# A change to a kernel

A Trainium2 kernel in raw Bass. Each change is traced through the code before it is run; then its result is given, and at the end why.

## The inputs

From the reference program:

~~~python
kernel_name = 'mk_gnn_resnorm_d4_gnn_r16_0c8bf1'
~~~

The reference program's inputs, by name, type and shape:

~~~text
x: float32 [6250, 256]
src: int32 [106250]
dst: int32 [106250]
edge_weight: float32 [106250]
L0_gnn_weight: float32 [256, 256]
L0_gnn_attn_l: float32 [4, 64]
L0_gnn_attn_r: float32 [4, 64]
L1_gnn_W: float32 [256, 256]
L2_gnn_W1: float32 [256, 256]
L2_gnn_b1: float32 [256]
L2_gnn_W2: float32 [256, 256]
L2_gnn_b2: float32 [256]
L3_gnn_W: float32 [256, 256]
~~~

## The kernel

This version passes the check below. Parts that the changes do not touch are left out, as marked.

~~~python
from contextlib import ExitStack
import concourse.bass as bass
from concourse import mybir
F32 = mybir.dt.float32
BF16 = mybir.dt.bfloat16
I32 = mybir.dt.int32
U32 = mybir.dt.uint32
U16 = mybir.dt.uint16
ALU = mybir.AluOpType
ACT = mybir.ActivationFunctionType
AX = mybir.AxisListType
N, D, E = 6250, 256, 106250
P = 128
NBK = 49
LAST = N - (NBK - 1) * P
EC = 831
ETAIL = E - (P - 1) * EC
NCH = E // P + NBK + 1
KC = 896
# ... lines 20 to 26 stand in the diff
class Queues:
    def __init__(self, sems):
        self.sem = sems
        self.n = {e: 0 for e in sems}
        self.dma_n = {}
        self.seen = {e: {} for e in list(sems) + ["sync"]}
        self.code = {e: [] for e in list(sems) + ["sync"]}
    def _waits(self, eng, waits):
        out = []
        for sem, val in waits:
            if self.seen[eng].get(sem, 0) < val:
                self.seen[eng][sem] = val
                out.append((sem, val))
        return out
    def op(self, eng, fn, *waits):
        self.n[eng] += 1
        self.code[eng].append((self._waits(eng, waits), fn, self.sem[eng], 1))
        return (self.sem[eng], self.n[eng])
    def dma(self, eng, fn, sem, *waits):
        self.dma_n[sem] = self.dma_n.get(sem, 0) + 16
        self.code[eng].append((self._waits(eng, waits), fn, sem, 16))
        return (sem, self.dma_n[sem])
    def plain(self, eng, fn, *waits):
        self.code[eng].append((self._waits(eng, waits), fn, None, 0))
    def branch(self, engines, inner, flag, *waits):
        for name in engines:
            def fn(eng, name=name):
# ... lines 54 to 61 stand in the diff
            if sem is not None:
                ins.then_inc(sem, by)
def program(nc, a, out):
    dr = lambda n, s, d=F32: nc.dram_tensor(n, s, d, kind="Internal").ap()
    T0, T1, T2, T3, T4 = (dr("T0", (N, 260)), dr("T1", (N + 1, D)), dr("T2", (N + 1, D)),
# ... lines 67 to 70 left out
    BKD, BKS = dr("BKD", (1, KC), I32), dr("BKS", (1, KC), I32)
    with ExitStack() as ctx:
        sb = lambda n, s, d=F32: ctx.enter_context(nc.sbuf_tensor(n, s, d))
        sem = lambda n: ctx.enter_context(nc.semaphore(n))
        X = sb("X", [P, NBK, D])
        ACC = sb("ACC", [P, NBK, AW])
        iot = sb("iot", [P, P])
        pid = sb("pid", [P, 1])
        ident = sb("ident", [P, P])
# ... lines 80 to 83 left out
        iok = sb("iok", [P, KC], F16)
        W0 = sb("W0", [P, 2, AW])
        W1, W2, W3, W4r = (sb(f"Wt{i}", [P, 2, D]) for i in range(4))
        W4 = W0
        b1, b2 = (sb(f"bc{i}", [P, D]) for i in range(2))
        hb = [sb(f"hb{i}", [P, D]) for i in range(3)]
        atl, atr, wtmp = hb
        keyi = [sb(f"keyi{i}", [P, EC], I32) for i in range(2)]
# ... lines 92 to 96 left out
        sc = [sb(f"sc{i}", [P, KC]) for i in range(2)]
        ti, tj = (t_[:, 0:EC].bitcast(I32) for t_ in sc)
        rk = sb("rk", [P, KC])
        cnt = sb("cnt", [P, NBK])
        s49 = [sb(f"s49{i}", [P, NBK]) for i in range(5)]
        i49 = [sb(f"i49{i}", [P, NBK], I32) for i in range(2)]
        bks7, bkst = sb("bks7", [P, 7]), sb("bkst", [P, 7])
# ... lines 104 to 110 stand in the diff
        row = sb("row", [1, KC], I32)
        flag = sb("flag", [1, 1], I32)
        srcN = sb("srcN", [P, NBK], I32)
# ... lines 114 to 119 stand in the diff
        M2 = [sb(f"M2{i}", [P, P]) for i in range(2)]
# ... lines 121 to 148 stand in the diff
                lambda t: op(V, lambda e: e.reciprocal(r[1], r[0]), root),
                lambda t: op(V, lambda e: e.tensor_tensor(r[2], r[1], r[1], ALU.mult), t),
                lambda t: op(V, lambda e: e.scalar_tensor_tensor(out=r[3], in0=src, scalar=-0.5, in1=r[2],
                                                                 op0=ALU.mult, op1=ALU.mult), t),
# ... lines 153 to 160 stand in the diff
        io = lambda t_, pat, cm: op(G_, lambda e: e.iota(t_, pat, base=0, channel_multiplier=cm,
                                                         allow_small_or_imprecise_dtypes=True))
        c_iot = io(iot[:, :], [[1, P]], 0)
# ... lines 164 to 166 left out
        c_iok = io(iok[:, :], [[1, KC]], 0)
# ... lines 168 to 187 left out
        for t_, n_, pad, z in ((LD, "dst", dlo[:, 0:PADN // P].bitcast(I32), z_p1),
                               (LS, "src", wD[:, 0:PADN // P].bitcast(I32), z_p0),
                               (LW, "edge_weight", wD[:, 0:PADN // P], z_p0)):
# ... lines 191 to 193 left out
        l_nodes = []
        for t_, n_ in ((srcN, "src"), (dstN, "dst")):
            l_nodes.append(load(t_[:, 0:48], a[n_][0:48 * P].rearrange("(b p) -> p b", p=P), slow=True))
            l_nodes.append(load(t_[0:LAST, 48:49], a[n_][48 * P:N].rearrange("(p o) -> p o", o=1), z_idx, slow=True))
        l_src = load_edges(keyi[1], a["src"], z_key[1])
        l_we = load_edges(we, a["edge_weight"], z_we)
        l_w = [load(t_[:, :, :], a[n_].rearrange("(t p) d -> p t d", p=P), eng=S)
               for t_, n_ in ((W1, "L1_gnn_W"), (W2, "L2_gnn_W1"), (W3, "L2_gnn_W2"), (W4r, "L3_gnn_W"))]
        l_b = [load(t_[:, :], a[n_].rearrange("(o d) -> o d", o=1).to_broadcast([P, D]), eng=S)
               for t_, n_ in ((b1, "L2_gnn_b1"), (b2, "L2_gnn_b2"))]
        z_rows = [load(t_[0:1, :], wD[0:1, 0:D], z_p0, eng=S) for t_ in (T1, T2, T3, T4)]
# ... lines 205 to 207 left out
        for t in range(2):
            for col, at in ((256, atr), (260, atl)):
                m_ = op(V, lambda e, t=t, at=at: e.tensor_tensor(wtmp[:, :], W0[:, t, 0:D], at[:, :], ALU.mult),
# ... lines 211 to 217 stand in the diff
            n = len(use["ph"])
            w_ph = [use["ph"][n - 2]] if n >= 2 else []
            for t in range(2):
                mt = op(T, lambda e, t=t: e.matmul(ph[:, 0:width], xt[:, t, :], Wt[:, t, 0:width],
                                                  start=t == 0, stop=t == 1), cp, *w_ph)
            use["xt"].append(mt)
            use["ph"].append(evac(ph, mt))
        def project(src_ap, Wt, width, ready, evac):
            n = len(use["pt"])
            pt, ph, xt = PT[n % 2], PH[n % 2], xT[n % 3]
            w_pt = [use["pt"][n - 2]] if n >= 2 else []
            op(T, lambda e: e.transpose(pt[:, 0:P], src_ap[:, 0:P], ident[:, :]), c_id, *ready, *w_pt)
            tr = op(T, lambda e: e.transpose(pt[:, P:2 * P], src_ap[:, P:2 * P], ident[:, :]))
# ... lines 231 to 236 stand in the diff
            return tr
        def rows_of(b):
            return LAST if b == NBK - 1 else P
        def split(key, lk, guard, op=op):
            t = op(V, lambda e: e.tensor_scalar(ti[:, :], key[:, :], 7, None, ALU.logical_shift_right), *lk, *guard)
# ... lines 242 to 248 stand in the diff
                w_ = [counts[b - 2]] if b >= 2 else []
                counts.append(op(V, lambda e, b=b: e.tensor_scalar(
                    mm[b % 2][:, :], hi[:, :], float(b), 0.0, ALU.is_equal, ALU.add, accum_out=cnt[:, b:b + 1]),
                    *key_tok, *w_, *guard))
                yield 0.5
            p1 = op(T, lambda e: e.matmul(b0[:, 0:NBK], lower[:, :], cnt[:, :], start=True, stop=True), counts[-1], c_lo, *guard)
            p2 = op(T, lambda e: e.matmul(b1_[:, 0:NBK], ones[:, :], cnt[:, :], start=True, stop=True), c_on)
            v = op(V, lambda e: e.tensor_scalar(i49[0][:, :], b1_[:, 0:NBK], 127.0, None, ALU.add), p2)
            v = op(V, lambda e: e.tensor_scalar(i49[1][:, :], i49[0][:, :], 7, None, ALU.logical_shift_right), v)
            v = op(V, lambda e: e.tensor_copy(s49[0][:, :], i49[1][:, :]), v)
            incl = op(V, lambda e: e.tensor_tensor_scan(s49[1][:, :], s49[0][:, :], zb[:, 0:NBK], 0.0, ALU.add, ALU.add), v, c_zb)
# ... lines 260 to 265 stand in the diff
                le, s49[1][:, :].unsqueeze(1).to_broadcast([P, 7, NBK]),
                kio[:, :].unsqueeze(2).to_broadcast([P, 7, NBK]), ALU.is_le), incl, c_kio)
            bt = op(V, lambda e: e.tensor_reduce(bks7[:, :], le, AX.X, ALU.add), u)
# ... lines 269 to 281 left out
        def slots(res, op=op, after=[]):
# ... lines 283 to 293 left out
        def degrees(res, bank, after, lag=1):
            groups, mms = [], []
            def products(n):
                x2, ol, oh, c0, g = groups[n]
                for i in range(g):
                    c = c0 + i
                    m_ = op(T, lambda e, ol=ol, oh=oh, i=i, c=c: e.matmul(
                        bank[:, 0:NBK], ol[:, :, i], oh[:, :, i], start=c == 0, stop=c == EC - 1), x2, *after)
                mms.append(m_)
            for n, c0 in enumerate(range(0, EC, 8)):
                g = min(8, EC - c0)
                B = big[n % 2]
                ol = B[:, 0:g * P].rearrange("p (j g) -> p j g", g=g)
                oh = B[:, 8 * P:8 * P + g * NBK].rearrange("p (j g) -> p j g", g=g)
                free = [mms[n - 2]] if n >= 2 else []
                op(V, lambda e, ol=ol, c0=c0, g=g: e.tensor_tensor(
                    ol, irep[:, :, 0:g], lof[:, c0:c0 + g].unsqueeze(1).to_broadcast([P, P, g]), ALU.is_equal),
                    *free, *after, c_rep)
                x2 = op(V, lambda e, oh=oh, c0=c0, g=g: e.tensor_tensor(
                    oh, irep[:, 0:NBK, 0:g], hi[:, c0:c0 + g].unsqueeze(1).to_broadcast([P, NBK, g]), ALU.is_equal))
                groups.append((x2, ol, oh, c0, g))
                if n >= lag:
                    products(n - lag)
                yield 0.95
            for n in range(len(groups) - lag, len(groups)):
                products(n)
            res["deg"] = mms[-1]
        def finish(gen):
            for _ in gen:
                pass
        t0_st = {}
        def t0_block(b):
# ... lines 326 to 331 left out
            project(X[:, b, :], W0, 264, [l_x[b // 6], *wa], evac)
        for b in range(T0_FIRST):
# ... lines 334 to 340 stand in the diff
        for t_, dram, i32 in ((KD, LD, 1), (KS, LS, 1), (KW, LW, 0)):
            for t in range(7):
                s_ = dma(G_, lambda e, t_=t_, dram=dram, t=t: e.indirect_dma_start(
                    t_[:, t * P:(t + 1) * P], None, dram,
                    bass.IndirectOffsetOnAxis(ap=sti[:, t:t + 1].bitcast(U32), axis=0)), s_sl, rD["starts"], *l_pad)
        deg = degrees(rD, PA[3], hk)
# ... lines 347 to 350 left out
        t0_done = [t0_st[0], t0_st[1]]
        g0 = []
# ... lines 353 to 362 stand in the diff
        v = op(V, lambda e: e.tensor_scalar(degI[:, :], degI[:, :], 1.0, None, ALU.max), v2)
        v = rsqrt_all(d1, degI[:, :], v)
        k1 = op(V, lambda e: e.tensor_tensor(d1[:, :], d1[:, :], dk[:, :], ALU.mult), v2, v)
# ... lines 366 to 370 left out
        msk = op(V, lambda e: e.tensor_tensor(v3(rk[:, :]), v3(scf[1]), bt7, ALU.is_equal), v, *rD["free"])
# ... lines 372 to 378 left out
        fl = op(V, lambda e: e.tensor_scalar(flag[:, :], PA[0][0:1, 0:1], float(E), None, ALU.is_equal), pt_)
        l_row = []
        bkl = load(BKD.rearrange("o (p t) -> (o p) t", t=7), bki[:, :], rD["bki"])
        cps = []
        for i, (src_, dst_, tk) in enumerate(((scf[0], idx[:, :], val), (scf[1], dlo[:, :], lv), (KW, wD[:, :], wv))):
            for h, (ta, tb) in enumerate(((0, 4), (4, 7))):
                bank = PA[(2 * i + h) % 3 + 1]
                g_ = [cps[2 * i + h - 3]] if 2 * i + h >= 3 else [rD["free"][1], k1]
                for t in range(ta, tb):
                    tr = op(T, lambda e, t=t, ta=ta, bank=bank, src_=src_: e.transpose(
                        bank[:, (t - ta) * P:(t - ta + 1) * P], src_[:, t * P:(t + 1) * P], ident[:, :]), tk, *g_)
# ... lines 390 to 396 stand in the diff
            small, ready, tok = [], [], {}
            def tiny():
# ... lines 399 to 413 stand in the diff
                    h["t"] = h["parts"](h.get("t"))
                small.extend([first, lambda: None, part, part, part, part, last])
# ... lines 416 to 431 stand in the diff
                if step >= NBK:
                    tiny()
                    tiny()
# ... lines 435 to 446 stand in the diff
                return do
            return [
# ... lines 449 to 457 left out
        hfree = {}
        heads = lambda t_: t_.rearrange("p (h d) -> p h d", h=4)
# ... lines 460 to 508 stand in the diff
                    cost = next(background, None)
                    if cost is None:
# ... lines 511 to 545 stand in the diff
        adr = scr[:, 2 * EC:3 * EC].bitcast(I32)
        zf = o2(V, lambda e: e.memset(scr[:, 0:2 * NCH], 0.0))
        zd = load(SLOTD.rearrange("(p k) o -> p (k o)", p=P), scr[:, 0:2 * NCH], zf, queue=fb)
        finish(slots(rF, op=o2, after=hk2))
# ... lines 550 to 568 left out
        v = o2(V, lambda e: e.tensor_copy(dlo[:, 0:NCH], dlo[:, 0:NCH].bitcast(I32)), v)
        v = o2(V, lambda e: e.tensor_scalar(idxi, idxi, 7, None, ALU.logical_shift_right), v)
# ... lines 571 to 582 stand in the diff
            f = op(V, lambda e: e.tensor_scalar(sc[0][:, 0:EC], keyi[0][:, :], 1.0, 128.0, ALU.add, ALU.mult), rS["slots"])
            f = op(V, lambda e: e.tensor_tensor(A_, sc[0][:, 0:EC], lof[:, :], ALU.add), f)
            f = op(V, lambda e: e.tensor_copy(ti, A_), f)
            yield 2.0
            f = op(V, lambda e: e.tensor_scalar(tj, ti, 1023, None, ALU.bitwise_and), f)
            f = op(V, lambda e: e.tensor_copy(B_, tj), f)
            f = op(V, lambda e: e.tensor_scalar(tj, ti, 10, None, ALU.logical_shift_right), f)
            f = op(V, lambda e: e.tensor_copy(A_, tj), f)
            yield 2.5
            f = op(V, lambda e: e.tensor_copy(ti, rk[:, 0:EC]), f)
            f = op(V, lambda e: e.tensor_scalar(tj, ti, 127, None, ALU.bitwise_and), f)
            f = op(V, lambda e: e.tensor_copy(L_, tj), f)
            yield 2.5
# ... lines 596 to 700 stand in the diff
        block.vector(lambda e: q.run("vector", e))
        block.scalar(lambda e: q.run("scalar", e))
# ... lines 703 to 718 left out
~~~

## The check

Each version is built for the chip and then run in the instruction-level simulator with its race detector on. The run must end, and the outputs must be finite and agree with the reference within bounds. A version can fail by a data race, a semaphore race, a deadlock, NaN or inf, wrong values, a read of memory that it has not written, or a refusal by the build. The simulator fills memory that was never written with NaN and refuses most reads of bytes that still belong to an earlier tile. The race detector takes semaphore waits and drains, with what follows from them, as order. Queue order serves between TensorE's matmuls and transposes, except in the row-tile case below; on another engine it does not order a compute instruction's write after an earlier compute instruction's read, whatever the distance. It also counts as data races, when nothing orders them, two engines on one PSUM bank and 32-partition quadrant, reads included; two matmuls from different row tiles of one tiling mode into one bank and quadrant; and two Pool instructions in which different Q7 cores both read or both write the same 16 partitions, the cores being counted from each operand's start partition. A wait on an engine's compute instruction covers its earlier compute instructions. Most reads of SBUF or PSUM bytes last written under another tensor's name are refused, padding included.

## Change 1, to the kernel above

~~~diff
--- before.py
+++ after.py
@@ -20,7 +20,10 @@
 PADN = (KC - E // P + 1) * P
 AW = 264
 EPS = 1e-5
-NG, NM, NA = 7, 4, 4
+NG, NM = 7, 4
+NCF, PER_BLOCK, SLACK = 860, 17.5, 2.5
+GROUPS = [0, 7, 14, 21, 28, 35, 42, 46, 49]
+GROUP_OF = [sum(b >= g for g in GROUPS[1:]) for b in range(NBK)]
 UNSLOTTED = float(127 + 128 * 1000)
 F16 = mybir.dt.float16
 T0_FIRST = 20
@@ -54,8 +57,55 @@
                 with eng.If(eng.value_load(flag, min_val=0, max_val=1) < 1):
                     inner.run(name, eng)
             self.plain(name, fn, *waits)
+    def either(self, flag, versions, keep, *waits):
+        before = (dict(self.n), dict(self.dma_n), {e: dict(v) for e, v in self.seen.items()})
+        copy_ = lambda d: {k: list(v) if isinstance(v, list) else v for k, v in d.items()}
+        kept = [copy_(d) for d in keep]
+        whole, made = self.code, []
+        for version in versions:
+            self.n, self.dma_n = dict(before[0]), dict(before[1])
+            self.seen = {e: dict(v) for e, v in before[2].items()}
+            for d, k_ in zip(keep, kept):
+                d.clear()
+                d.update(copy_(k_))
+            self.code = {e: [] for e in whole}
+            version()
+            made.append((self.n, self.dma_n, self.seen, self.code))
+        (n0, m0, e0, _), (n1, m1, e1, _) = made
+        self.n = {e: max(n0[e], n1[e]) for e in n0}
+        for n_, _, _, code in made:
+            for e in n_:
+                rest = self.n[e] - n_[e]
+                if rest:
+                    at = max(i for i, c in enumerate(code[e]) if c[2] is self.sem[e])
+                    w_, fn, sem_, by = code[e][at]
+                    code[e][at] = (w_, fn, sem_, by + rest)
+        self.dma_n = {**m0, **m1}
+        assert all(m0[s_] == m1[s_] for s_ in m0 if s_ in m1)
+        self.seen = {e: {s_: min(v, e1[e].get(s_, 0)) for s_, v in e0[e].items()} for e in e0}
+        last = {self.sem[e]: self.n[e] for e in self.n}
+        def settle(x):
+            if isinstance(x, list):
+                return [settle(y) for y in x]
+            if isinstance(x, tuple) and len(x) == 2 and x[0] in last and x[1] > before[0][by_sem[x[0]]]:
+                return (x[0], last[x[0]])
+            return x
+        by_sem = {self.sem[e]: e for e in self.n}
+        for d in keep:
+            for k_ in d:
+                d[k_] = settle(d[k_])
+        self.code = whole
+        for name in whole:
+            def fn(eng, name=name):
+                with eng.If(eng.value_load(flag, min_val=0, max_val=1) < 1):
+                    self.play(made[0][3][name], eng)
+                with eng.Else():
+                    self.play(made[1][3][name], eng)
+            self.plain(name, fn, *waits)
     def run(self, name, eng):
-        for waits, fn, sem, by in self.code[name]:
+        self.play(self.code[name], eng)
+    def play(self, code, eng):
+        for waits, fn, sem, by in code:
             for s, v in waits:
                 eng.wait_ge(s, v)
             ins = fn(eng)
@@ -104,7 +154,7 @@
         bki = sb("bki", [P, 7], I32)
         sti = sb("sti", [P, 7], I32)
         scr = sb("scr", [P, 4 * 832])
-        big = [sb(f"big{i}", [P, 8 * (P + NBK)], F16) for i in range(2)]
+        big = [sb(f"big{i}", [P, 8 * (P + NBK)], F16) for i in range(3)]
         wD = sb("wD", [P, KC])
         idx = sb("idx", [P, KC], U32)
         dlo = sb("dlo", [P, KC])
@@ -114,6 +164,8 @@
         dstN = sb("dstN", [P, NBK], I32)
         degI, degS = sb("degI", [P, NBK]), sb("degS", [P, NBK])
         d1, d2, d3, dk = (sb(f"d{i}", [P, NBK]) for i in range(4))
+        vpe = sb("vpe", [P, NBK])
+        late_, okD, okS = sb("late", [P, 1]), sb("okD", [1, 1], I32), sb("okS", [1, 1], I32)
         G = [sb(f"G{i}", [P, D + 1]) for i in range(NG)]
         M = [sb(f"M{i}", [P, P]) for i in range(NM)]
         xT = [sb(f"xT{i}", [P, 2, P]) for i in range(3)]
@@ -121,28 +173,32 @@
         st = sb("st", [P, NBK, 6])
         mv = sb("mv", [P, NBK, 2])
         rstd, nmr = sb("rstd", [P, NBK]), sb("nmr", [P, NBK])
-        rq = [sb(f"rq{i}", [P, NBK]) for i in range(4)]
+        rq, rqs = ([sb(f"{n_}{i}", [P, NBK]) for i in range(4)] for n_ in ("rq", "rqs"))
         al = sb("al", [P, NBK, 4])
         alb = sb("alb", [P, NBK, 4])
         amx = sb("amx", [P, NBK])
         tot = sb("tot", [P, 1])
-        PA = [ctx.enter_context(nc.psum_tensor(f"PA{i}", [P, 512], F32)) for i in range(NA)]
+        PA = [ctx.enter_context(nc.psum_tensor(f"PA{i}", [P, 512], F32)) for i in range(4)]
         PT = [ctx.enter_context(nc.psum_tensor(f"PT{i}", [P, 512], F32)) for i in range(2)]
         PH = [ctx.enter_context(nc.psum_tensor(f"PH{i}", [P, 512], F32)) for i in range(2)]
         q = Queues({e: sem(f"s_{e}") for e in ("vector", "scalar", "tensor", "gpsimd")})
         fb = Queues({e: sem(f"f_{e}") for e in ("vector", "scalar", "tensor", "gpsimd")})
         op, dma = q.op, q.dma
         V, S, T, G_ = "vector", "scalar", "tensor", "gpsimd"
-        s_g = [sem(f"s_g{i}") for i in range(NG)]
         s_st = [sem(f"s_st{i}") for i in range(2)]
         s_sD, s_out, s_sl = sem("s_sD"), sem("s_out"), sem("s_sl")
-        s_l0 = [sem(f"s_l0{i}") for i in range(7)]
+        s_l0 = [sem(f"s_l0{i}") for i in range(len(GROUPS) - 1)]
         ndma = [0]
+        sems_ = {}
+        def by_name(n_):
+            if n_ not in sems_:
+                sems_[n_] = sem(n_)
+            return sems_[n_]
         def load(dst, src, *waits, eng="sync", slow=False, queue=None):
             ndma[0] += 1
             return (queue or q).dma(eng, lambda e: e.dma_start(dst, src, allow_slow_non_contiguous=slow),
-                                    sem(f"s_ld{ndma[0]}"), *waits)
-        def rsqrt(dst, src, sl, tok):
+                                    by_name(f"s_ld{ndma[0]}"), *waits)
+        def rsqrt(dst, src, sl, tok, rq=rq):
             r = [t_[:, sl] for t_ in rq]
             root = op(S, lambda e: e.activation(r[0], src, ACT.Sqrt), tok)
             parts = [
@@ -153,8 +209,8 @@
                 lambda t: op(V, lambda e: e.scalar_tensor_tensor(out=dst[:, sl], in0=r[3], scalar=1.5, in1=r[1],
                                                                  op0=ALU.add, op1=ALU.mult), t)]
             return lambda t: parts.pop(0)(t)
-        def rsqrt_all(dst, src, tok):
-            part, t = rsqrt(dst, src, slice(0, NBK), tok), None
+        def rsqrt_all(dst, src, tok, rq=rq):
+            part, t = rsqrt(dst, src, slice(0, NBK), tok, rq), None
             for _ in range(4):
                 t = part(t)
             return t
@@ -211,7 +267,7 @@
                         l_w0, *l_at, *wa)
                 wa = [op(V, lambda e, t=t, col=col: e.tensor_reduce(
                     W0[:, t, col:col + 4], wtmp[:, :].rearrange("p (h d) -> p h d", h=4), AX.X, ALU.add), m_)]
-        use = {"pt": [], "ph": [], "xt": []}
+        use = {"pt": [], "ph": [], "xt": [], "tr": []}
         held = []
         def multiply():
             xt, ph, Wt, width, cp, evac = held.pop(0)
@@ -231,6 +287,7 @@
             w_xt = [use["xt"][n - 3]] if n >= 3 else []
             cp = op(S, lambda e: e.copy(xt[:, :, :].rearrange("p t n -> p (t n)"), pt[:, 0:2 * P]), tr, *w_xt)
             use["pt"].append(cp)
+            use["tr"].append(tr)
             if held:
                 multiply()
             held.append((xt, ph, Wt, width, cp, evac))
@@ -242,7 +299,7 @@
             t1 = op(V, lambda e: e.tensor_copy(hi[:, :], ti[:, :]), t)
             t2 = op(V, lambda e: e.tensor_scalar(tj[:, :], key[:, :], 127, None, ALU.bitwise_and))
             return [t1, op(V, lambda e: e.tensor_copy(lof[:, :], tj[:, :]), t2)]
-        def chunk_map(res, banks, key_tok, guard, op=op, starts=False):
+        def chunk_map(res, banks, key_tok, guard, ok, op=op, starts=False):
             b0, b1_ = banks
             counts = []
             for b in range(NBK):
@@ -260,6 +317,10 @@
             v = op(V, lambda e: e.tensor_tensor(s49[2][:, :], s49[1][:, :], s49[0][:, :], ALU.subtract), incl)
             v = op(V, lambda e: e.tensor_scalar(s49[3][:, :], s49[2][:, :], 128.0, -1.0, ALU.mult, ALU.add), v)
             res["base"] = op(V, lambda e: e.tensor_tensor(s49[4][:, :], b0[:, 0:NBK], s49[3][:, :], ALU.add), v, p1)
+            u = op(V, lambda e: e.scalar_tensor_tensor(out=cnt[:, :], in0=iot[:, 0:NBK], scalar=-PER_BLOCK, in1=s49[1][:, :],
+                                                       op0=ALU.mult, op1=ALU.add), incl, p1, p2)
+            u = op(V, lambda e: e.tensor_reduce(late_[:, :], cnt[:, :], AX.X, ALU.max), u)
+            res["ok"] = op(V, lambda e: e.tensor_scalar(ok[:, :], late_[0:1, :], PER_BLOCK + SLACK, None, ALU.is_le), u)
             yield 2.0
             le = rk[:, 0:7 * NBK].rearrange("p (t b) -> p t b", t=7)
             u = op(V, lambda e: e.tensor_tensor(
@@ -334,7 +395,7 @@
             t0_block(b)
         hk = split(keyi[0], l_dst, [])
         rD = {}
-        finish(chunk_map(rD, (PA[0], PA[1]), hk, [], starts=True))
+        finish(chunk_map(rD, (PA[0], PA[1]), hk, [], okD, starts=True))
         KD, KS = (scr[:, i * KC:(i + 1) * KC].bitcast(I32) for i in range(2))
         KW = scr[:, 2 * KC:3 * KC]
         sl = []
@@ -353,10 +414,10 @@
         for b in range(NBK):
             dma(G_, lambda e, b=b: e.indirect_dma_start(
                 ACC[:, b, 0:260], None, T0, bass.IndirectOffsetOnAxis(ap=dstN[:, b:b + 1].bitcast(U32), axis=0)),
-                s_l0[b // 7], *t0_done, *l_nodes)
+                s_l0[GROUP_OF[b]], *t0_done, *l_nodes)
             g0.append(dma(G_, lambda e, b=b: e.indirect_dma_start(
                 al[:, b, :], None, TL, bass.IndirectOffsetOnAxis(ap=srcN[:, b:b + 1].bitcast(U32), axis=0)),
-                s_l0[b // 7], *t0_done, *l_nodes))
+                s_l0[GROUP_OF[b]], *t0_done, *l_nodes))
         finish(deg)
         v = op(V, lambda e: e.tensor_copy(degI[:, :], PA[3][:, 0:NBK]), rD["deg"])
         v2 = op(V, lambda e: e.tensor_scalar(dk[:, :], degI[:, :], 0.0, None, ALU.is_gt), v)
@@ -390,7 +451,7 @@
                 dv = dst_.rearrange("p (k t) -> p t k", t=7)[:, ta:tb, :]
                 cps.append(op(V, lambda e, dv=dv, bank=bank, ta=ta, tb=tb: e.tensor_copy(
                     dv, bank[:, 0:(tb - ta) * P].rearrange("p (t k) -> p t k", k=P)), tr, *l_pad, *z_rows))
-        def transition(stages, then, more=[], before=None):
+        def transition(stages, then, before=None):
             stages = stages + [
                 lambda b, tok: op(V, lambda e: e.bn_stats(st[:, b, :], X[:, b, :]), tok),
                 lambda b, tok: op(V, lambda e: e.bn_aggr(mv[:, b, :], st[:, b, :]), tok)]
@@ -399,15 +460,15 @@
                 if small:
                     small.pop(0)()
             def normalize(g, stt):
-                s7 = slice(7 * g, 7 * g + 7)
+                sg = slice(GROUPS[g], GROUPS[g + 1])
                 h = {}
                 def first():
-                    t = op(V, lambda e: e.tensor_scalar(dk[:, s7], mv[:, s7, 1], EPS, None, ALU.add), stt, *more)
-                    h["parts"] = rsqrt(rstd, dk[:, s7], s7, t)
+                    t = op(V, lambda e: e.tensor_scalar(vpe[:, sg], mv[:, sg, 1], EPS, None, ALU.add), stt)
+                    h["parts"] = rsqrt(rstd, vpe[:, sg], sg, t)
                 def last():
-                    t = op(V, lambda e: e.scalar_tensor_tensor(out=nmr[:, s7], in0=mv[:, s7, 0], scalar=-1.0,
-                                                               in1=rstd[:, s7], op0=ALU.mult, op1=ALU.mult), h["t"])
-                    for b in range(7 * g, 7 * g + 7):
+                    t = op(V, lambda e: e.scalar_tensor_tensor(out=nmr[:, sg], in0=mv[:, sg, 0], scalar=-1.0,
+                                                               in1=rstd[:, sg], op0=ALU.mult, op1=ALU.mult), h["t"])
+                    for b in range(GROUPS[g], GROUPS[g + 1]):
                         ready.append((b, op(S, lambda e, b=b: e.activation(
                             X[:, b, :], X[:, b, :], ACT.Identity, bias=nmr[:, b:b + 1], scale=rstd[:, b:b + 1]), t)))
                 def part():
@@ -416,16 +477,20 @@
             done_ = 0
             step = 0
             while done_ < NBK:
-                if before is not None and step % 7 == 0 and step < NBK:
-                    small.extend(before(step // 7 + 1))
+                if before is not None:
+                    for g in range(len(GROUPS) - 1):
+                        if step == before[1](g):
+                            small.extend(before[0](g))
                 for j in reversed(range(len(stages))):
                     b = step - j
                     if 0 <= b < NBK:
+                        yield min(step, NBK - 1)
                         tok[b] = stages[j](b, tok.get(b))
                         tiny()
-                        if j == len(stages) - 1 and b % 7 == 6:
-                            normalize(b // 7, tok[b])
+                        if j == len(stages) - 1 and b + 1 in GROUPS:
+                            normalize(GROUP_OF[b], tok[b])
                 if ready:
+                    yield min(step, NBK - 1)
                     then(*ready.pop(0))
                     done_ += 1
                 tiny()
@@ -435,12 +500,11 @@
                 step += 1
         soft = {}
         def softmax(g):
-            if g >= 7:
-                return []
-            s7 = slice(7 * g, 7 * g + 7)
+            s7 = slice(GROUPS[g], GROUPS[g + 1])
+            n7 = GROUPS[g + 1] - GROUPS[g]
             A_, B_ = al[:, s7, :], alb[:, s7, :]
-            bc = lambda t_: t_[:, s7].unsqueeze(2).to_broadcast([P, 7, 4])
-            h = {"t": g0[7 * g + 6]}
+            bc = lambda t_: t_[:, s7].unsqueeze(2).to_broadcast([P, n7, 4])
+            h = {"t": g0[GROUPS[g + 1] - 1]}
             def nxt(eng, fn):
                 def do():
                     h["t"] = soft[g] = op(eng, fn, h["t"])
@@ -460,49 +524,68 @@
         mix = [
             lambda b, tok: op(V, lambda e: e.tensor_tensor(
                 heads(ACC[:, b, 0:D]), heads(ACC[:, b, 0:D]), alb[:, b, :].unsqueeze(2).to_broadcast([P, 4, 64]),
-                ALU.mult), soft[b // 7]),
+                ALU.mult), soft[GROUP_OF[b]]),
             lambda b, tok: op(V, lambda e: e.tensor_reduce(
                 hb[b % 3][:, 0:64], ACC[:, b, 0:D].rearrange("p (h d) -> p d h", h=4), AX.X, ALU.add), tok,
                 *([hfree[b - 3]] if b >= 3 else []))]
+        zeroed = {}
+        def clear(b):
+            if b + 1 in GROUPS:
+                sg = slice(GROUPS[GROUP_OF[b]], b + 1)
+                zeroed[0] = op(V, lambda e: e.memset(ACC[:, sg, 0:D + 1], 0.0), hfree[b])
         def spread(b, tok):
             hfree[b] = op(V, lambda e: e.tensor_tensor(
                 heads(X[:, b, :]), heads(X[:, b, :]), hb[b % 3][:, 0:64].unsqueeze(1).to_broadcast([P, 4, 64]), ALU.add),
                 tok, xt0)
+            clear(b)
             return hfree[b]
         regs = {}
         hist = {"gfree": [], "mfree": [], "afree": []}
-        def aggregate(table, weighted, ready, width=D, background=None, share=0.0):
+        npass = [0]
+        def aggregate(table, weighted, ready, banks, width=D, background=None, share=0.0, chunks=NCH, units=None):
             gs, ms, mm_, adds = [], [], [], []
             credit = 0.0
+            na = len(banks)
+            s_g = [by_name(f"s_g{npass[0]}_{chunks}_{i}") for i in range(NG)]
+            need = None if units is None else next(units)
             def add(k):
                 if k % 4 == 0:
                     def ld(e, k=k):
                         h = (k // 4) % 2
                         if h not in regs:
                             regs[h] = [e.alloc_register(f"bk{h}_{i}") for i in range(4)]
-                        e.load(regs[h], row[0:1, k:k + 4])
+                        e.load(regs[h], rowt[0][0:1, k:k + 4])
                         regs["v"] = [e.snap(r_, min_val=0, max_val=AW * (NBK - 1)) for r_ in regs[h]]
                     q.plain(V, ld, *ready)
                 accf = ACC[:, :, :].rearrange("p b w -> p (b w)")
                 def fn(e, k=k):
                     o = accf[:, bass.ds(regs["v"][k % 4], width)]
-                    return e.tensor_tensor(o, o, PA[k % NA][:, 0:width], ALU.add)
+                    return e.tensor_tensor(o, o, banks[k % na][:, 0:width], ALU.add)
                 adds.append(op(V, fn, mm_[k], *adds[-1:]))
-            for k in range(NCH):
+                hist["added"] = adds[-1]
+            rowt = [row]
+            if "src" in hist:
+                rowt = [rowS]
+            idx_, dlo_ = (idxS, dloS) if "src" in hist else (idx, dlo)
+            def onehot(k):
+                mf = [mm_[k - NM]] if k >= NM else hist["mfree"]
+                if weighted:
+                    fn = lambda e, k=k: e.tensor_scalar(M[k % NM][:, :], iot[:, :], dlo_[:, k:k + 1], wD[:, k:k + 1],
+                                                        ALU.is_equal, ALU.mult)
+                else:
+                    fn = lambda e, k=k: e.tensor_scalar(M[k % NM][:, :], iot[:, :], dlo_[:, k:k + 1], None, ALU.is_equal)
+                ms.append(op(V, fn, *mf, *ready))
+            onehot(0)
+            for k in range(chunks):
                 gf = [mm_[k - NG]] if k >= NG else hist["gfree"]
                 gs.append(dma(G_, lambda e, k=k: e.indirect_dma_start(
-                    G[k % NG][:, 0:D], None, table, bass.IndirectOffsetOnAxis(ap=idx[:, k:k + 1], axis=0)),
+                    G[k % NG][:, 0:D], None, table, bass.IndirectOffsetOnAxis(ap=idx_[:, k:k + 1], axis=0)),
                     s_g[k % NG], *gf, *ready))
-                mf = [mm_[k - NM]] if k >= NM else hist["mfree"]
-                if weighted:
-                    fn = lambda e, k=k: e.tensor_scalar(M[k % NM][:, :], iot[:, :], dlo[:, k:k + 1], wD[:, k:k + 1],
-                                                        ALU.is_equal, ALU.mult)
-                else:
-                    fn = lambda e, k=k: e.tensor_scalar(M[k % NM][:, :], iot[:, :], dlo[:, k:k + 1], None, ALU.is_equal)
-                ms.append(op(V, fn, *mf, *ready))
-                af = [adds[k - NA]] if k >= NA else hist["afree"]
+                if k + 1 < chunks:
+                    onehot(k + 1)
+                af = [adds[k - na]] if k >= na else hist["afree"]
                 wc = [op(S, lambda e, k=k: e.copy(G[k % NG][:, D:D + 1], wD[:, k:k + 1]), *gf, *ready)] if width > D else []
-                mm_.append(op(T, lambda e, k=k: e.matmul(PA[k % NA][:, 0:width], M[k % NM][:, :], G[k % NG][:, 0:width],
+                mm_.append(op(T, lambda e, k=k: e.matmul(banks[k % na][:, 0:width], M[k % NM][:, :], G[k % NG][:, 0:width],
                                                          start=True, stop=True), gs[k], ms[k], *wc, *af))
                 credit += share
                 while background is not None and credit > 0:
@@ -511,35 +594,63 @@
                         background = None
                     else:
                         credit -= cost
-                if k >= 2:
-                    add(k - 2)
-            add(NCH - 2)
-            add(NCH - 1)
+                if k >= 1:
+                    add(k - 1)
+                    if need is not None and k >= PER_BLOCK * (need + 1) + SLACK:
+                        need = next(units, None)
+            add(chunks - 1)
             assert background is None
-            hist["gfree"], hist["mfree"], hist["afree"] = [mm_[-1]], [mm_[-1]], [adds[-1]]
-            return adds[-1]
-        def table_from(scale, TAB, Wt, wtok, both=True):
-            toks = []
+            hist["gfree"], hist["mfree"] = [mm_[-1]], [mm_[-1]]
+            hist["afree"] = [adds[-1]] + hist.pop("bank", [])
+            while need is not None:
+                need = next(units, None)
+        def layer(flagAP, ok, end, background=None, **kw):
+            first_load = ndma[0]
+            def version(chunks):
+                ndma[0] = first_load
+                units = end()
+                bg = background() if background is not None else None
+                if chunks == NCH:
+                    aggregate(chunks=NCH, background=bg, **kw)
+                    finish(units)
+                else:
+                    aggregate(chunks=NCF, background=bg, units=units, **kw)
+                if held:
+                    multiply()
+            q.either(flagAP, [lambda: version(NCH), lambda: version(NCF)], [use, hist, rS, tabs], ok)
+            npass[0] += 1
+        tabs = {}
+        def table_from(scale, TAB, Wt, wtok, stok, both=True, stage=False):
+            tabs["toks"] = toks = []
             def make(b, tok, src=None):
                 src = X[:, b, :] if src is None else src
+                dst = G[b % NG][:, 0:D] if stage else ACC[:, b, 0:D]
                 def evac(ph, mt):
+                    w_ = [mt, stok(b)] + ([toks[b - NG]] if stage and b >= NG else [])
                     if b % 2 and both:
-                        t = op(S, lambda e: e.activation(ACC[:, b, 0:D], ph[:, 0:D], ACT.Copy, scale=scale[:, b:b + 1]), mt)
+                        t = op(S, lambda e: e.activation(dst, ph[:, 0:D], ACT.Copy, scale=scale[:, b:b + 1]), *w_)
                     else:
-                        t = op(V, lambda e: e.tensor_scalar(ACC[:, b, 0:D], ph[:, 0:D], scale[:, b:b + 1], None, ALU.mult), mt)
+                        t = op(V, lambda e: e.tensor_scalar(dst, ph[:, 0:D], scale[:, b:b + 1], None, ALU.mult), *w_)
                     r = rows_of(b)
-                    toks.append(dma("sync", lambda e: e.dma_start(TAB[1 + b * P:1 + b * P + r, :], ACC[0:r, b, 0:D]),
-                                    s_st[b % 2], t))
+                    toks.append(dma("sync", lambda e: e.dma_start(TAB[1 + b * P:1 + b * P + r, :], dst[0:r, :]),
+                                    by_name(f"s_sg{b % NG}") if stage else s_st[b % 2], t))
                     return t
                 return project(src, Wt, D, [tok, *wtok], evac)
-            return toks, make
-        toks, then = table_from(d1, T1, W1, l_w)
+            return make
+        then = table_from(d1, T1, W1, l_w, lambda b: k1, stage=True)
         for f in softmax(0):
             f()
-        transition(mix + [spread], then, [k1], before=softmax)
+        finish(transition(mix + [spread], then, before=(softmax, lambda g: GROUPS[g - 1] if g else -1)))
         multiply()
+        toks = tabs["toks"]
+        for i in range(2):
+            for j in range(2):
+                t = op(T, lambda e, i=i, j=j: e.transpose(PT[i][:, j * P:(j + 1) * P], W4r[:, j, i * P:(i + 1) * P],
+                                                          ident[:, :]), *l_w, *use["pt"][-2:])
+            wt = op(S, lambda e, i=i: e.copy(W4[:, i, 0:D], PT[i][:, 0:D]), t)
+        use["pt"][-2:] = [wt, wt]
         o2 = fb.op
-        alld = [toks[-1], toks[-2], cps[-1], fl, k1]
+        alld = [*toks[-NG:], cps[-1], fl, k1]
         hk2 = split(keyi[0], [], [], op=o2)
         rF = {"base": rD["base"], "free": []}
         pay = scr[:, 0:2 * EC].rearrange("p (c o) -> p c o", o=2)
@@ -571,12 +682,13 @@
         fb.plain(V, lambda e: None, v)
         q.branch((V, G_, "sync"), fb, flag[0:1, 0:1], *alld)
         l_row = [load(row[:, :], BKD[:, :], bkl)]
-        zacc = op(V, lambda e: e.memset(ACC[:, :, 0:D + 1], 0.0), *toks[-2:])
         rS = {}
         def by_src():
-            hs = split(keyi[1], l_src, [zacc])
+            w_ = [*cps, k1, *l_row]
+            hs = split(keyi[1], l_src, w_)
             yield 2.0
-            yield from chunk_map(rS, (PH[0], PH[1]), hs, [zacc, use["ph"][-1], use["ph"][-2], k1])
+            bank = [PA[3][:, i * 64:(i + 1) * 64] for i in range(3)]
+            yield from chunk_map(rS, bank[:2], hs, w_, okS)
             rS["bk"] = load(BKS.rearrange("o (p t) -> (o p) t", t=7), bki[:, :], rS["bki"])
             yield from slots(rS)
             A_, B_, L_, K_ = (scr[:, i * 832:i * 832 + EC] for i in range(4))
@@ -596,105 +708,126 @@
             f = op(V, lambda e: e.tensor_scalar(tj, ti, 7, None, ALU.logical_shift_right), f)
             rS["pay"] = op(V, lambda e: e.tensor_copy(K_, tj), f)
             yield 2.0
-            yield from degrees(rS, PH[0], [rS["base"], *hs])
-            v = op(V, lambda e: e.tensor_scalar(degS[:, :], PH[0][:, 0:NBK], 1.0, None, ALU.add), rS["deg"])
-            use["ph"] += [v] * 6
-            use["pt"] += [use["pt"][-2], use["pt"][-1]] * 3
-            use["xt"] += use["xt"][-3:] * 2
-            rS["k3"] = rsqrt_all(d3, degS[:, :], v)
-        done = aggregate(T1, False, [*toks[-2:], *z_rows, *l_row, zacc], width=D + 1, background=by_src(), share=0.42)
-        w_ = op(V, lambda e: e.tensor_scalar(degI[:, :], ACC[:, :, D], 1.0, None, ALU.add), done)
-        v2 = op(V, lambda e: e.tensor_scalar(dk[:, :], degI[:, :], 0.0, None, ALU.is_gt), w_)
-        v3_ = op(V, lambda e: e.tensor_scalar(degI[:, :], degI[:, :], 1e-30, None, ALU.max), v2)
-        v3_ = rsqrt_all(d2, degI[:, :], v3_)
-        k2 = op(V, lambda e: e.tensor_tensor(d2[:, :], d2[:, :], dk[:, :], ALU.mult), v3_)
-        def add_scaled(scale, done_):
+            yield from degrees(rS, bank[2], [rS["base"], *hs])
+            v = op(V, lambda e: e.tensor_scalar(degS[:, :], bank[2][:, 0:NBK], 1.0, None, ALU.add), rS["deg"])
+            hist["bank"] = [v]
+            rS["k3"] = rsqrt_all(d3, degS[:, :], v, rqs)
+        dg = {}
+        def degree(g):
+            sg = slice(GROUPS[g], GROUPS[g + 1])
+            h = {}
+            def start():
+                h["t"] = op(V, lambda e: e.tensor_scalar(degI[:, sg], ACC[:, sg, D], 1.0, None, ALU.add), hist["added"])
+            def mask():
+                h["t"] = op(V, lambda e: e.tensor_scalar(dk[:, sg], degI[:, sg], 0.0, None, ALU.is_gt), h["t"])
+            def floor():
+                h["t"] = op(V, lambda e: e.tensor_scalar(degI[:, sg], degI[:, sg], 1e-30, None, ALU.max), h["t"])
+                h["parts"] = rsqrt(d2, degI[:, sg], sg, h["t"])
+            def part():
+                h["t"] = h["parts"](h["t"])
+            def masked():
+                dg[g] = op(V, lambda e: e.tensor_tensor(d2[:, sg], d2[:, sg], dk[:, sg], ALU.mult), h["t"])
+            return [start, mask, floor, part, part, part, part, masked]
+        def add_scaled(scale):
             return lambda b, tok: op(V, lambda e: e.scalar_tensor_tensor(
                 out=X[:, b, :], in0=ACC[:, b, 0:D], scalar=scale[:, b:b + 1], in1=X[:, b, :],
-                op0=ALU.mult, op1=ALU.add), done_)
-        toks, then = table_from(d2, T2, W2, l_w)
-        transition([add_scaled(d1, done)], then, [k2])
-        multiply()
+                op0=ALU.mult, op1=ALU.add), hist["added"])
+        def end1():
+            then = table_from(d2, T2, W2, l_w, lambda b: dg[GROUP_OF[b]])
+            yield from transition([add_scaled(d1)], then, before=(degree, lambda g: GROUPS[g + 1] - 1))
+        ready1 = [*toks[-NG:], *z_rows, *l_row, zeroed[0], *cps, k1]
+        hist["gfree"], hist["afree"] = toks[-NG:], [*cps, k1]
+        layer(okD[0:1, 0:1], rD["ok"], end1, by_src, table=T1, weighted=False, ready=ready1, banks=PA[0:3], width=D + 1,
+              share=0.43)
         def permute(piece, out_):
             pv = scr[:, piece * 832:piece * 832 + EC]
             npv = rk[:, 0:EC]
             rS["n"] = op(V, lambda e: e.tensor_scalar(npv, pv, -1.0, None, ALU.mult), rS["pay"], rS.get("p0", rS["pay"]))
             L_, K_ = (scr[:, i * 832:i * 832 + EC] for i in (2, 3))
-            oh = [big[i][:, 0:NCH] for i in range(2)]
-            ol = [big[i][:, NCH:NCH + P] for i in range(2)]
+            oh = [big[i][:, 0:NCH] for i in range(3)]
+            ol = [big[i][:, NCH:NCH + P] for i in range(3)]
             ab = M2
             rd, rl, mms = [], [], []
-            w0 = [use["pt"][-1], use["pt"][-2], rS["pay"], rS["deg"], c_iok, rS["n"]]
+            w0 = [*hist["afree"], rS["pay"], rS["deg"], c_iok, rS["n"]]
             def products(c):
-                op(T, lambda e: e.matmul(PT[0][:, 0:512], ol[c % 2], oh[c % 2][:, 0:512], start=c == 0, stop=c == EC - 1),
+                op(T, lambda e: e.matmul(PA[2][:, 0:512], ol[c % 3], oh[c % 3][:, 0:512], start=c == 0, stop=c == EC - 1),
                    rd[c], rl[c])
-                mms.append(op(T, lambda e: e.matmul(PT[1][:, 0:NCH - 512], ol[c % 2], oh[c % 2][:, 512:NCH],
+                mms.append(op(T, lambda e: e.matmul(PA[3][:, 0:NCH - 512], ol[c % 3], oh[c % 3][:, 512:NCH],
                                                     start=c == 0, stop=c == EC - 1)))
             for c in range(EC):
-                free = [mms[c - 2]] if c >= 2 else w0
-                rd.append(op(V, lambda e, c=c: e.tensor_scalar(oh[c % 2], iok[:, 0:NCH], K_[:, c:c + 1], None,
+                free = [mms[c - 3]] if c >= 3 else w0
+                rd.append(op(V, lambda e, c=c: e.tensor_scalar(oh[c % 3], iok[:, 0:NCH], K_[:, c:c + 1], None,
                                                                ALU.is_equal), *free))
                 v = op(S, lambda e, c=c: e.activation(ab[c % 2][:, :], iot[:, :], ACT.Abs, bias=L_[:, c:c + 1], scale=-1.0),
                        *(w0 if c < 2 else [rl[c - 2]]))
-                rl.append(op(S, lambda e, c=c: e.activation(ol[c % 2], ab[c % 2][:, :], ACT.Relu, bias=pv[:, c:c + 1],
+                rl.append(op(S, lambda e, c=c: e.activation(ol[c % 3], ab[c % 2][:, :], ACT.Relu, bias=pv[:, c:c + 1],
                                                             scale=npv[:, c:c + 1]), v, *free))
                 if c >= 1:
                     products(c - 1)
                 yield 1.0
             products(EC - 1)
-            e1 = op(S, lambda e: e.copy(out_[:, 0:512], PT[0][:, 0:512]), mms[-1])
-            e1 = op(S, lambda e: e.copy(out_[:, 512:NCH], PT[1][:, 0:NCH - 512]))
+            e1 = op(S, lambda e: e.copy(out_[:, 0:512], PA[2][:, 0:512]), mms[-1])
+            e1 = op(S, lambda e: e.copy(out_[:, 512:NCH], PA[3][:, 0:NCH - 512]))
             rS[f"p{piece}"] = e1
-            use["pt"] += [e1] * 6
-            use["ph"] += [use["ph"][-2], use["ph"][-1]] * 3
-            use["xt"] += use["xt"][-3:] * 2
-        done = aggregate(T2, True, [*toks[-2:], *z_rows], background=permute(0, sc[0]), share=1.0)
-        toks, then = table_from(d2, T3, W3, l_w, both=False)
-        tr, hv = [], {}
-        def hidden(b):
-            h_ = hb[b % 3]
-            v = op(V, lambda e: e.scalar_tensor_tensor(out=h_[:, :], in0=ACC[:, b, 0:D], scalar=d2[:, b:b + 1],
-                                                       in1=b1[:, :], op0=ALU.mult, op1=ALU.add),
-                   done, *l_b, *([tr[b - 3]] if b >= 3 else []))
-            hv[b] = op(S, lambda e: e.activation(h_[:, :], h_[:, :], ACT.Relu), v)
-        hidden(0)
-        hidden(1)
-        for b in range(NBK):
-            if b + 2 < NBK:
-                hidden(b + 2)
-            tr.append(then(b, hv[b], hb[b % 3][:, :]))
-        multiply()
-        done = aggregate(T3, True, [*toks[-2:], *z_rows], background=permute(1, sc[1]), share=1.0)
-        v = op(V, lambda e: e.scalar_tensor_tensor(out=rk[:, 0:NCH], in0=sc[0][:, 0:NCH], scalar=1024.0, in1=sc[1][:, 0:NCH],
-                                                   op0=ALU.mult, op1=ALU.add), rS["p0"], rS["p1"])
-        idxs = idx[:, 0:NCH].bitcast(I32)
-        v = op(V, lambda e: e.tensor_copy(idxs, rk[:, 0:NCH]), v, done)
-        v1 = op(V, lambda e: e.tensor_scalar(dlo[:, 0:NCH].bitcast(I32), idxs, 127, None, ALU.bitwise_and), v)
-        v2 = op(V, lambda e: e.tensor_copy(dlo[:, 0:NCH], dlo[:, 0:NCH].bitcast(I32)), v1)
-        v3_ = op(V, lambda e: e.tensor_scalar(idxs, idxs, 7, None, ALU.logical_shift_right), v1)
-        rdS = [v2, v3_, load(row[:, :], BKS[:, :], rS["bk"], done)]
+            hist["bank"] = [e1]
+        halves = PA[0:2]
+        def end2():
+            then = table_from(d2, T3, W3, l_w, lambda b: k1, both=False)
+            tr, hv = [], {}
+            def hidden(b):
+                h_ = hb[b % 3]
+                v = op(V, lambda e: e.scalar_tensor_tensor(out=h_[:, :], in0=ACC[:, b, 0:D], scalar=d2[:, b:b + 1],
+                                                           in1=b1[:, :], op0=ALU.mult, op1=ALU.add),
+                       hist["added"], *l_b, *([tr[b - 3]] if b >= 3 else []))
+                hv[b] = op(S, lambda e: e.activation(h_[:, :], h_[:, :], ACT.Relu), v)
+            for b in range(NBK + 2):
+                if b < NBK:
+                    yield b
+                    hidden(b)
+                if b >= 2:
+                    yield min(b, NBK - 1)
+                    tr.append(then(b - 2, hv[b - 2], hb[(b - 2) % 3][:, :]))
+        layer(okD[0:1, 0:1], rD["ok"], end2, lambda: permute(0, sc[0]), table=T2, weighted=True,
+              ready=tabs["toks"][-2:], banks=halves, share=1.0)
+        idxS, dloS = scr[:, 0:NCH].bitcast(U32), scr[:, NCH:2 * NCH]
+        rowS = scr[0:1, 2 * NCH:3 * NCH].bitcast(I32)
+        def contents():
+            yield from permute(1, sc[1])
+            w_ = [rS["p0"], rS["p1"]]
+            v = op(V, lambda e: e.scalar_tensor_tensor(out=rk[:, 0:NCH], in0=sc[0][:, 0:NCH], scalar=1024.0,
+                                                       in1=sc[1][:, 0:NCH], op0=ALU.mult, op1=ALU.add), *w_)
+            yield 1.0
+            idxs, dlos = idxS.bitcast(I32), dloS.bitcast(I32)
+            v = op(V, lambda e: e.tensor_copy(idxs, rk[:, 0:NCH]), v)
+            yield 1.0
+            v1 = op(V, lambda e: e.tensor_scalar(dlos, idxs, 127, None, ALU.bitwise_and), v)
+            yield 1.0
+            v2 = op(V, lambda e: e.tensor_copy(dloS, dlos), v1)
+            yield 1.0
+            v3_ = op(V, lambda e: e.tensor_scalar(idxs, idxs, 7, None, ALU.logical_shift_right), v1)
+            rS["src"] = [v2, v3_, load(rowS, BKS[0:1, 0:NCH], rS["bk"], *w_)]
+            yield 1.0
         def biased(b, tok):
             return op(V, lambda e: e.scalar_tensor_tensor(out=hb[b % 3][:, :], in0=ACC[:, b, 0:D], scalar=d2[:, b:b + 1],
-                                                          in1=b2[:, :], op0=ALU.mult, op1=ALU.add), done, tr[-1],
-                      *([hv[("r", b - 3)]] if b >= 3 else []))
+                                                          in1=b2[:, :], op0=ALU.mult, op1=ALU.add), hist["added"],
+                      *([use["br"][b - 3]] if b >= 3 else [*use["tr"][-1:]]))
         def add_relu(b, tok):
-            hv[("r", b)] = op(V, lambda e: e.scalar_tensor_tensor(
+            t = op(V, lambda e: e.scalar_tensor_tensor(
                 out=X[:, b, :], in0=hb[b % 3][:, :], scalar=0.0, in1=X[:, b, :], op0=ALU.max, op1=ALU.add), tok)
-            return hv[("r", b)]
-        for i in range(2):
-            for j in range(2):
-                t = op(T, lambda e, i=i, j=j: e.transpose(PA[i][:, j * P:(j + 1) * P], W4r[:, j, i * P:(i + 1) * P],
-                                                          ident[:, :]), *l_w, *hist["afree"])
-            wt = op(S, lambda e, i=i: e.copy(W4[:, i, 0:D], PA[i][:, 0:D]), t)
-        hist["afree"] = hist["afree"] + [wt]
-        toks, then = table_from(d3, T4, W4, [wt])
-        transition([biased, add_relu], then, [rS["k3"]])
-        multiply()
-        done = aggregate(T4, False, [*toks[-2:], *z_rows, *rdS])
+            use["br"].append(t)
+            return t
+        def end3():
+            use["br"] = []
+            then = table_from(d3, T4, W4, [wt], lambda b: rS["k3"])
+            yield from transition([biased, add_relu], then)
+        layer(okD[0:1, 0:1], rD["ok"], end3, contents, table=T3, weighted=True,
+              ready=tabs["toks"][-2:], banks=halves, share=1.0)
         def store(b, tok):
             r = rows_of(b)
             dma("sync", lambda e: e.dma_start(out[b * P:b * P + r, :], X[0:r, b, :]), s_out, tok)
-        transition([add_scaled(d3, done)], store)
+        hist["src"] = True
+        layer(okS[0:1, 0:1], rS["ok"], lambda: transition([add_scaled(d3)], store), table=T4, weighted=False,
+              ready=[*tabs["toks"][-2:], *rS["src"]], banks=halves)
         q.plain("sync", lambda e: e.wait_ge(s_out, q.dma_n[s_out]), *l_we, *l_src, *l_pad)
         block = ctx.enter_context(nc.Block())
         block.sync(lambda e: q.run("sync", e))
~~~

### Trace

1. Hunks in order.
- Constants: NA dropped, NCF=860, PER_BLOCK=17.5, SLACK=2.5, eight GROUPS.
- `either`/`play`: two versions of a pass under If/Else on all five queues, with counts evened out.
- SBUF: third `big`, `vpe`, `late_`, `okD`, `okS`, `rqs`.
- Semaphores by name; `s_l0` eight.
- `use["tr"]`.
- `chunk_map` rewrites `cnt` and writes `ok`.
- `transition` becomes a generator with `vpe`.
- `softmax` by group; `clear` zeroes ACC per group.
- `aggregate` takes banks, chunks and units, with add lag 1 and early `onehot`.
- T1 rows staged in G; W4 transposes moved to PT.
- `by_src` on PA[3], `permute` on PA[2]/PA[3], `degree` per group.
- `idxS`, `dloS`, `rowS` inside `scr`.

2. Is the fast chunk bound right? `cnt = s49[1] - 17.5*b`, its max goes to `late_`, and `ok = late_ <= 20`. So incl[b] <= 17.5(b+1)+2.5. For b=48 that is 860 = NCF, so every real chunk runs. A unit needing block b resumes when `k >= PER_BLOCK * (need + 1) + SLACK`, just after `add(k - 1)`, so chunks 0..k-1 are added and incl[b]-1 <= k-1. Block 0 resumes at k=20, block 24 at k=440. Block 48 needs k=860, never reached in the loop, so trailing padding chunks meet no block already released as 48. `cnt` is overwritten after `p1, p2`, the two matmul readers. The bound is exact.

3. Do the semaphores survive two versions? NCH is 830+49+1=880, so twenty chunks differ: V by 40, T by 20, S by 20 in layer 1. `code[e][at] = (w_, fn, sem_, by + rest)` puts the remainder on the last counted instruction, and `settle` raises every kept token of an engine semaphore newer than `before` to that final value. Tokens that cross a pass sit in `use`, `hist`, `rS`, `tabs`, all in `keep`. `dg` does not, but only end1 reads it. Gather semaphores carry `chunks` in their names; loads reset `ndma[0] = first_load`, so names and totals match and the assertion holds. `seen` takes the minimum. The Trainium skill gives 1 as the compute increment; whether a larger one is refused is not shown, and `then_inc(sem, by)` takes any number.

4. Can any queue wait on something created later? At k=1 V holds onehot(2), then add(0) waiting mm 0. T at k=2 with two banks waits adds[0]; adds holds 0..k-2 there, so `adds[k - na]` exists for na 2 and 3. onehot(k+1) waits mm_[k-3], existing. At the end add(859) closes the pass. Each wait names an earlier-created instruction, and the flag load in every queue waits `ok`. No cycle.

5. Is the background exhausted before `assert background is None`? Layer 1 gives 0.43*860=369.8 credit, against 0.42*880=369.6 before, and the yields in `by_src` are unchanged in number and cost. Layer 2: 831 units against 860. Layer 3: 831 plus five or so against 860. The assertion holds.

6. PSUM. Layer 1 sums in PA[0:3]; `bank` is three 64-column pieces of PA[3]. p2's start clears the bits of p1 in the same bank but not its data, and p1 is one complete matmul. `degrees` waits `rS["base"]`, the last V read of that bank, so its T writes do not meet the reader; it is then the only group there. `permute` waits `hist["afree"]`, which contains both the last add and `hist.pop("bank")`, before writing PA[2]/PA[3], while the sums use PA[0:2]. Layer 3's permute waits e1 likewise. Projections own PT/PH; the W4 transposes wait `use["pt"][-2:]` and leave wt there. No two engines meet in a bank.

7. ACC during overlap. The S or V evacuation of block b follows add_scaled (or hidden) through X or hb, the transpose, the copy and mt; the release rule keeps later adds on higher blocks. The next pass starts with `onehot(0)` waiting `ready`, and the last two s_st totals cover all 49 stores, hence all evacuations. In layer 1 `clear` waits hfree[b], which covers the mix reads of the group, and ready1 holds the last memset. Closed, if the dynamic slice is judged by its actual address.

8. G staging: block b waits toks[b-7] on its own semaphore, so one transfer is in flight per slot; layer 1 gathers wait `toks[-NG:]`. Columns 0:256 are written before each store reads them.

9. Does `degree` precede its use? For g=0, at step 6 eight items enter `small`; the first runs after `yield min(step, NBK - 1)`, when block 6 is released. normalize(0) enters later in the same FIFO, so dg[0] exists before any `then(0)`. rq is shared by degree and normalize, but normalize's Sqrt waits a V instruction later than degree's reads; `rqs` separates the background root. vpe replaces dk in normalize, so in this pass dk has one user.

10. Softmax for the short groups: group 7 enters at step 42 and is first used at step 46, leaving about six `tiny` calls a step, some 24. The list body is left out, in nine lines, so its length is not seen; nine lines suggest fewer than 24 items. Whether those lines hold a literal 7 is not shown.

11. `scr` reuse. idxS is 0:880, dloS 880:1760, rowS 1760:2640 on partition 0. These overlay the payload pieces, L_ and K_ read by S and V. The first write and the load wait `p0` and `p1`; e1 follows mms[-1], which waited the last rd and rl, so all readers are done. Layer 4 waits `rS["src"]`. k:k+4 ends at 880.

12. big[2] is first written whole over the columns T reads (880+128 <= 1416); slots free by mms[c-3].

13. Removed `zacc` stood after the branch in V's queue, and S and G waited for it; `zeroed[0]` stands before the branch. When the fallback runs, S's read of wD and G's read of idx rest on l_row only, which follows the branch on sync. Most of the fallback's closing lines are left out, and that path needs flag 0, which a slot total of E avoids. This is a possible weakness off the normal path.

14. Space: growth is about 2832+196+784 bytes, roughly 3.8 KiB; the total cannot be formed, as declarations at lines 80-83 and 92-96 are left out. Visible tensors come to about 195.8 kB of about 212,800 bytes, so it fits unless the unseen ones exceed about 17 kB. One-hot constants, edge weights and hi/lof plausibly stay under that.

15. Weighing: no certain fault follows from the printed lines. The riskiest new access is the early rewriting of ACC blocks while chunks are still added, closed by `k >= PER_BLOCK * (need + 1) + SLACK` with the `late_` test. Remaining doubts are space, the builder's If/Else on every queue, and step 13. The forecast is a pass.

Verdict before the run: it passes the check (chance of passing: 70 in 100).

### Result

The version passed the check.

## Why change 1 passed

A near version failed with a data race:

~~~text
PsumBankConflict: PSUM bank conflict (core 0): DVE READ(PA1) and the earlier PE WRITE(PA1) both use PSUM bank 1, partitions 0-31, and nothing orders them: the earlier instruction is PE instruction #5810 and engine DVE is only synchronized with PE instructions through #5807.
Prior Instruction I-120560 :  PE Matmult wait:S[s_vector]>=5770 out=[dt.float32@PA1_set+256:[[512, 128], [1, 256]]] in=[dt.float32@G5_set:[[257, 128], [1, 256]], dt.float32@M3_set:[[128, 128], [1, 128]]] start_tensor_calc=True stop_tensor_calc=True tile_size=(128, 128) tile_position=(0, 0)  update:S[s_tensor]++1
[cut]
~~~

From that version to this one (the hunks that bear on the fault; 4 others are left out):

~~~diff
--- before.py
+++ after.py
@@ -591,9 +595,8 @@
                     else:
                         credit -= cost
-                if k >= 2:
-                    add(k - 2)
-                    if need is not None and k - 1 >= PER_BLOCK * (need + 1) + SLACK:
+                if k >= 1:
+                    add(k - 1)
+                    if need is not None and k >= PER_BLOCK * (need + 1) + SLACK:
                         need = next(units, None)
-            add(chunks - 2)
             add(chunks - 1)
             assert background is None
@@ -768,5 +771,5 @@
             rS[f"p{piece}"] = e1
             hist["bank"] = [e1]
-        halves = [PA[i][:, j * D:(j + 1) * D] for i in range(2) for j in range(2)]
+        halves = PA[0:2]
         def end2():
             then = table_from(d2, T3, W3, l_w, lambda b: k1, both=False)
~~~

The easiest place to break is the PSUM bank shared by TensorE's next chunk and VectorE's add. In the two-bank layers `halves = PA[0:2]` gives each chunk a whole bank. The matmul for chunk k waits `adds[k - na]` with na = 2. That is the add which last read the bank, and `add(k)` itself waits `mm_[k]`. The other bank is free for overlap.

The near version had `halves = [PA[i][:, j * D:(j + 1) * D] ...]`: four accumulators, two in each bank. There chunks with k%4 of 2 and 3 share PA1, while a matmul's accumulator wait named only the add four chunks back.

Its message shows a PE write of `PA1_set+256` with `M3` and `G5`, so k%4 = 3, against a DVE read of PA1. The reader is likely the add of the preceding chunk, which knew PE only through #5807. The gap to #5810 fits two background matmuls plus this one.

The rule is in the stated check and in the message. The Trainium skill also says that different engines on one bank and quadrant collide even at disjoint columns. The shift to `add(k - 1)` goes with it: with two banks and the old lag, `adds[k - na]` would not yet exist when the matmul is queued.

On a chip. No chip run of this version is shown, and a pass in the simulator leaves that open.

The trace in hindsight. The forecast was right. 

Steps 4 and 6 decide it: "T at k=2 with two banks waits adds[0]", and the sums in PA[0:2] kept apart from PA[2]/PA[3]. They were not joined into the point that matters, one accumulator to a bank. Step 15 ranked the ACC release rule as riskiest instead.

Step 14 recounts to 195,804 visible bytes, leaving about 17,000. That step, step 10 and the padding chunks of step 2 rested on left-out lines. The pass settles space, the If/Else on every queue, the larger increments and the softmax length for this build and simulator.

Step 13's possible weakness is still in the passing version: the fallback path with flag 0 was likely not run.

To carry over. When accumulators of an overlapped matmul and add loop are moved to other PSUM slices, map each chunk to its bank, not its columns. Then check that each matmul waits for the last read by another engine of that bank and quadrant.
